# A change to a kernel

A Trainium2 kernel in Tile for eight cores. Each change is traced through the code before it is run; then its result is given, and at the end why.

## The inputs

From the reference program:

~~~python
kernel_name = 'mk_adj_preln_d1_adj_r2_12b02e'
~~~

The reference program's inputs, by name, type and shape, before any split over the cores:

~~~text
x: bfloat16 [8, 1024, 256]
adj: bfloat16 [8, 1024, 1024]
L0_gnn_W1: bfloat16 [512, 256]
L0_gnn_b1: bfloat16 [512]
L0_gnn_gamma: bfloat16 [512]
L0_gnn_beta: bfloat16 [512]
L0_gnn_W2: bfloat16 [256, 512]
L0_gnn_b2: bfloat16 [256]
~~~

## The kernel

This version passes the check below.

~~~python
from concourse import bass, mybir
import concourse.tile as tile
from concourse.masks import make_identity
from concourse.libnrt import get_dma_mask_from_physical, logical_to_physical_core_id, PhysicalAddress
F32 = mybir.dt.float32
BF16 = mybir.dt.bfloat16
I32 = mybir.dt.int32
ACT = mybir.ActivationFunctionType
OP = mybir.AluOpType
ENG = mybir.EngineType
MESH = ("core_a", "core_b", "hbm")
P = 128
KB = 8
D = 256
HID = 512
EPS = 1e-5
TINY = 1.1754944e-38
def input_shard_spec():
    return {"x": (MESH, None, None), "adj": (MESH, None, None)}
def kernel(tc, ins, outs):
    nc = tc.nc
    x, adj = ins["x"], ins["adj"]
    W1, b1 = ins["L0_gnn_W1"], ins["L0_gnn_b1"]
    gamma, beta = ins["L0_gnn_gamma"], ins["L0_gnn_beta"]
    W2, b2 = ins["L0_gnn_W2"], ins["L0_gnn_b2"]
    out = outs[0]
    out_v = out.rearrange("r (k p) d -> p r k d", p=P)
    pe, dve, act, pool = nc.tensor, nc.vector, nc.scalar, nc.gpsimd
    with (
        tc.sbuf_pool(name="sb", bufs=1) as sb,
        tc.sbuf_pool(name="wk", bufs=3) as wk,
        tc.psum_pool(name="ps", bufs=1) as ps,
    ):
        every = [sb.tile([P, 8, D], BF16, name=f"every{k}") for k in range(KB)]
        y = [sb.tile([P, D], BF16, name=f"y{k}") for k in range(KB)]
        x_sb = sb.tile([P, KB, D], BF16, name="x_sb")
        adj_sb = [sb.tile([P, KB, D], BF16, name=f"adj{q}") for q in range(4)]
        x_v = x[0].rearrange("(k p) d -> p k d", p=P)
        adj_v = adj[0].rearrange("(k p) e -> p k e", p=P)
        b1_sb = sb.tile([4, P], BF16, name="b1_sb")
        gamma_b = sb.tile([P, HID], BF16, name="gamma_b")
        w2_sb = sb.tile([P, 2, HID], BF16, name="w2_sb")
        wrow = sb.tile([P, 1024], BF16, name="wrow")
        beta_b = sb.tile([P, HID], BF16, name="beta_b")
        b2_b = sb.tile([P, D], BF16, name="b2_b")
        ident = sb.tile([P, P], BF16, name="ident")
        ones = sb.tile([P, 1], BF16, name="ones")
        epsc = sb.tile([P, 1], F32, name="epsc")
        junkw = sb.tile([P, 512], BF16, name="junkw")
        h_sb = sb.tile([P, KB, D + 8], BF16, name="h_sb")
        mv = sb.tile([P, KB, 2], F32, name="mv")
        rs = sb.tile([P, KB], F32, name="rs")
        nmr = sb.tile([P, KB], F32, name="nmr")
        H = sb.tile([P, KB, 1024], BF16, name="H")
        HT = sb.tile([P, KB, 1024], BF16, name="HT")
        deg = sb.tile([P, KB], F32, name="deg")
        Be = sb.tile([P, KB], F32, name="Be")
        m1 = sb.tile([P, KB, D], BF16, name="m1")
        Ds = sb.tile([P, KB], F32, name="Ds")
        Dr = sb.tile([P, KB], F32, name="Dr")
        Dn = sb.tile([P, KB], F32, name="Dn")
        Dnh = sb.tile([P, KB], BF16, name="Dnh")
        Dnb = sb.tile([P, 1024], F32, name="Dnb")
        Dc = sb.tile([P, 2, KB], F32, name="Dc")
        rows = sb.tile([1, 3, HID], BF16, name="rows")
        orow = sb.tile([1, P], BF16, name="orow")
        dprod = sb.tile([P, KB, 1024], BF16, name="dprod")
        nwmean = sb.tile([P, 2], F32, name="nwmean")
        vec = sb.tile([P, 4], F32, name="vec")
        w1t = sb.tile([P, 2, HID], BF16, name="w1t")
        w2g = sb.tile([P, 2, HID], BF16, name="w2g")
        w2n = sb.tile([P, 2, HID], BF16, name="w2n")
        wsum = sb.tile([P, 2], F32, name="wsum")
        w2c = sb.tile([P, 4, D], BF16, name="w2c")
        vcol = sb.tile([P, 2], F32, name="vcol")
        vch = sb.tile([P, 2], BF16, name="vch")
        v_b = sb.tile([P, D], F32, name="v_b")
        base = sb.tile([P, KB, D], F32, name="base")
        xb = sb.tile([P, KB, D], F32, name="xb")
        tT = sb.tile([P, 2, 1024], BF16, name="tT")
        rT = sb.tile([P, 4, 1024], BF16, name="rT")
        r2T = sb.tile([P, 4, 1024], BF16, name="r2T")
        xw2 = sb.tile([P, KB, D], BF16, name="xw2")
        mean = sb.tile([P, KB], F32, name="mean")
        var = sb.tile([P, KB], F32, name="var")
        rstd = sb.tile([P, KB], F32, name="rstd")
        m2 = sb.tile([P, KB, D], BF16, name="m2")
        Hb = lambda k, e: H[:, k, e * P : (e + 1) * P]
        b1c = lambda hb: vec[:, hb : hb + 1]
        def acc(shape, name, dt=F32):
            return ps.tile(shape, dt, name=name, tag="acc", bufs=6)
        def side(shape, name, dt=F32):
            return ps.tile(shape, dt, name=name, tag="side", bufs=2)
        def load(eng, t, src):
            eng.dma_start(out=t, in_=src)
        def bn(k):
            st = wk.tile([P, 6], F32, name="bst")
            dve.bn_stats(st[:], x_sb[:, k, :])
            return st
        def aggr(k, st):
            dve.bn_aggr(mv[:, k, :], st[:])
        def ln_root(lo, hi):
            act.activation(rs[:, lo:hi], mv[:, lo:hi, 1], ACT.Abs_reciprocal_sqrt, bias=epsc[:])
            pool.tensor_scalar(nmr[:, lo:hi], mv[:, lo:hi, 0], -1.0, None, OP.mult)
        def ln_coef(lo, hi):
            pool.tensor_tensor(nmr[:, lo:hi], nmr[:, lo:hi], rs[:, lo:hi], OP.mult)
        def norm_pool(k):
            pool.tensor_scalar(h_sb[:, k, 0:D], x_sb[:, k, :], rs[:, k : k + 1], nmr[:, k : k + 1], OP.mult, OP.add)
            pool.tensor_scalar(h_sb[:, k, 0:D], h_sb[:, k, 0:D], 0.0, None, OP.max)
        def norm_act(k):
            act.activation(h_sb[:, k, 0:D], x_sb[:, k, :], ACT.Relu, bias=nmr[:, k : k + 1], scale=rs[:, k : k + 1])
        def norm_dve(k):
            dve.tensor_scalar(h_sb[:, k, 0:D], x_sb[:, k, :], rs[:, k : k + 1], nmr[:, k : k + 1], OP.mult, OP.add)
            dve.tensor_scalar(h_sb[:, k, 0:D], h_sb[:, k, 0:D], 0.0, None, OP.max)
        def compare(q):
            dve.tensor_scalar(H[:, :, q * D : (q + 1) * D], adj_sb[q][:], 0.0, None, OP.not_equal)
        def transpose_load(g):
            c, e = g // 2 * 512, g % 2 * 4
            nc.sync.dma_start_transpose(out=HT[:, e : e + 4, c : c + 512], in_=adj[0, c : c + 512, e * P : (e + 4) * P])
        def transpose_compare(g):
            c, e = g // 2 * 512, g % 2 * 4
            dve.tensor_scalar(HT[:, e : e + 4, c : c + 512], HT[:, e : e + 4, c : c + 512], 0.0, None, OP.not_equal)
        sps = {}
        def s_mm(e, lo, hi):
            if lo == 0:
                sps[e] = acc([P, D + 1], "sp")
            for k in range(lo, hi):
                pe.matmul(sps[e][:], lhsT=Hb(k, e), rhs=h_sb[:, k, 0 : D + 1], start=k == 0, stop=k == KB - 1)
        def s_out(e):
            dve.tensor_scalar(deg[:, e : e + 1], sps[e][:, D : D + 1], 1.0, None, OP.max)
            dve.reciprocal(Be[:, e : e + 1], deg[:, e : e + 1])
            act.activation(m1[:, e, :], sps[e][:, 0:D], ACT.Copy, scale=Be[:, e : e + 1])
        def d_row(k):
            dve.scalar_tensor_tensor(dprod[:, k, :], H[:, k, :], 1.0, wrow[:], OP.mult, OP.mult, accum_out=Dc[:, 0, k : k + 1])
        def d_prod(eng, k, lo=0, hi=1024):
            eng.tensor_tensor(dprod[:, k, lo:hi], H[:, k, lo:hi], wrow[:, lo:hi], OP.mult)
        def d_sum(k, lo=0, hi=1024):
            act.activation(dprod[:, k, lo:hi], dprod[:, k, lo:hi], ACT.Copy, accum_out=Dc[:, lo // 512, k : k + 1])
        tps = {}
        def t_mm(ch, db, lo, hi):
            if lo == 0:
                tps[ch, db] = acc([P, 512], "tps")
            for e in range(lo, hi):
                pe.matmul(tps[ch, db][:], lhsT=m1[:, e, db * P : (db + 1) * P], rhs=HT[:, e, ch * 512 : (ch + 1) * 512], start=e == 0, stop=e == KB - 1)
        def t_out(ch, db):
            cs = slice(ch * 512, (ch + 1) * 512)
            dve.tensor_tensor(tT[:, db, cs], tps[ch, db][:], Dnb[:, cs], OP.mult)
        def dn_row(ch):
            dps = side([P, 512], "dps")
            for j in range(4):
                k = ch * 4 + j
                pe.matmul(dps[:, j * P : (j + 1) * P], lhsT=Dnh[:, k : k + 1].to_broadcast([P, P]), rhs=ident[:], start=j == 0, stop=j == 3)
            act.copy(Dnb[:, ch * 512 : (ch + 1) * 512], dps[:])
        def r_group(ch, hb):
            cs = slice(ch * 512, (ch + 1) * 512)
            rps = acc([P, 512], "rps")
            for db in range(2):
                pe.matmul(rps[:], lhsT=w1t[:, db, hb * P : (hb + 1) * P], rhs=tT[:, db, cs], start=db == 0, stop=db == 1)
            act.activation(rT[:, hb, cs], rps[:], ACT.Relu, bias=b1c(hb))
            dve.tensor_tensor(r2T[:, hb, cs], rT[:, hb, cs], rT[:, hb, cs], OP.mult)
        def stats(ch):
            ks = slice(ch * 4, ch * 4 + 4)
            stat = side([P, 2, 4], "stat")
            for q, src in ((0, rT), (1, r2T)):
                for j in range(4):
                    k = ch * 4 + j
                    for hb in range(4):
                        pe.matmul(stat[:, q, j : j + 1], lhsT=src[:, hb, k * P : (k + 1) * P], rhs=ones[:], start=q == 0 and j == 0 and hb == 0, stop=q == 1 and j == 3 and hb == 3)
            dve.tensor_scalar(mean[:, ks], stat[:, 0, :], 1.0 / HID, None, OP.mult)
            dve.tensor_tensor(var[:, ks], mean[:, ks], mean[:, ks], OP.mult)
            dve.scalar_tensor_tensor(var[:, ks], stat[:, 1, :], 1.0 / HID, var[:, ks], OP.mult, OP.subtract)
            dve.tensor_scalar(var[:, ks], var[:, ks], 0.0, None, OP.max)
            act.activation(rstd[:, ks], var[:, ks], ACT.Abs_reciprocal_sqrt, bias=epsc[:])
        def xw2_mm(k):
            xps = acc([P, D], "xps")
            for hb in range(4):
                pe.matmul(xps[:], lhsT=rT[:, hb, k * P : (k + 1) * P], rhs=w2c[:, hb, :], start=hb == 0, stop=hb == 3)
            return xps
        def xw2_out(k, xps):
            if k % 2 == 0:
                act.activation(xw2[:, k, :], xps[:], ACT.Copy, scale=rstd[:, k : k + 1])
            else:
                dve.tensor_scalar(xw2[:, k, :], xps[:], rstd[:, k : k + 1], None, OP.mult)
        mps = {}
        def m_mm(e, lo, hi):
            if lo == 0:
                mps[e] = (side if e == 1 else acc)([P, D], "mps")
            for k in range(lo, hi):
                pe.matmul(mps[e][:], lhsT=Hb(k, e), rhs=xw2[:, k, :], start=k == 0, stop=k == KB - 1)
        def m_out(e):
            dve.scalar_tensor_tensor(m2[:, e, :], mps[e][:], Be[:, e : e + 1], v_b[:], OP.mult, OP.add)
        with tc.manual_schedule(engines={ENG.SP, ENG.PE, ENG.DVE, ENG.Activation, ENG.Pool}):
            row = lambda v: v.rearrange("(o d) -> o d", o=1)
            load(nc.sync, x_sb[:, 0:2, :], x_v[:, 0:2, :])
            load(nc.sync, x_sb[:, 2:4, :], x_v[:, 2:4, :])
            load(nc.sync, adj_sb[0][:], adj_v[:, :, 0:D])
            load(nc.sync, x_sb[:, 4:8, :], x_v[:, 4:8, :])
            load(nc.sync, adj_sb[1][:], adj_v[:, :, D : 2 * D])
            load(nc.sync, rows[:, 0:2, :].rearrange("o a d -> o (a d)"), adj[0, 0:1, :])
            load(nc.sync, rows[:, 2, :], row(gamma))
            load(nc.sync, b1_sb[:], b1.rearrange("(a p) -> a p", p=P))
            for q in range(2, 4):
                load(nc.sync, adj_sb[q][:], adj_v[:, :, q * D : (q + 1) * D])
            transpose_load(0)
            transpose_load(1)
            load(nc.sync, w2_sb[:], W2.rearrange("(a p) d -> p a d", p=P))
            transpose_load(2)
            transpose_load(3)
            nc.sync.dma_start_transpose(out=w1t[:], in_=W1[:, :])
            load(nc.sync, beta_b[:], row(beta).to_broadcast([P, HID]))
            load(nc.sync, b2_b[:], row(b2).to_broadcast([P, D]))
            dve.memset(junkw[:], 0.0)
            dve.memset(epsc[:], EPS)
            act.activation(rstd[:, 0:1], epsc[:], ACT.Abs_reciprocal_sqrt, bias=epsc[:])
            dve.memset(orow[:], 1.0)
            make_identity(nc, ident[:])
            pool.memset(h_sb[:, :, D : D + 1], 1.0)
            pool.memset(ones[:], 1.0)
            pool.memset(Dc[:], 0.0)
            def warm(n):
                wps = side([P, 512], "wps")
                for i in range(n):
                    pe.matmul(wps[:], lhsT=junkw[:, 0:P], rhs=junkw[:], start=True, stop=True)
            warm(11)
            st = {}
            st[0], st[1] = bn(0), bn(1)
            aggr(0, st[0])
            aggr(1, st[1])
            ln_root(0, 2)
            st[2] = bn(2)
            ln_coef(0, 2)
            norm_act(0)
            st[3] = bn(3)
            aggr(2, st[2])
            aggr(3, st[3])
            ln_root(2, 4)
            norm_act(1)
            compare(0)
            ln_coef(2, 4)
            norm_act(2)
            norm_pool(3)
            st[4], st[5] = bn(4), bn(5)
            aggr(4, st[4])
            aggr(5, st[5])
            ln_root(4, 6)
            st[6] = bn(6)
            ln_coef(4, 6)
            norm_act(4)
            norm_pool(5)
            compare(1)
            st[7] = bn(7)
            aggr(6, st[6])
            aggr(7, st[7])
            ln_root(6, 8)
            ln_coef(6, 8)
            norm_act(6)
            norm_dve(7)
            for k in range(4):
                s_mm(0, k, k + 1)
                s_mm(1, k, k + 1)
            s_mm(2, 0, 4)
            s_mm(3, 0, 4)
            for i, dst in enumerate((wrow[:, 0:512], wrow[:, 512:1024], gamma_b[:])):
                bps = (acc if i == 2 else side)([P, 512], "bps")
                pe.matmul(bps[:], lhsT=orow[:], rhs=rows[:, i, :], start=True, stop=True)
                act.copy(dst, bps[:])
            vps = acc([P, 4], "vps", BF16)
            pe.transpose(vps[:], b1_sb[:], ident[0:4, 0:4])
            act.copy(vec[:], vps[:])
            for e in range(4):
                s_mm(e, 4, KB)
            for k in range(5, KB):
                d_prod(pool, k, 0, 512)
            compare(2)
            s_out(0)
            s_out(1)
            compare(3)
            s_out(2)
            s_out(3)
            for k in range(5, KB):
                d_prod(pool, k, 512, 1024)
            d_prod(pool, 4)
            for e in range(4, KB):
                s_mm(e, 0, KB)
            d_prod(dve, 2)
            transpose_compare(0)
            s_out(4)
            d_sum(2)
            d_prod(dve, 3)
            s_out(5)
            d_sum(3)
            for k in range(5, KB):
                d_sum(k, 0, 512)
            s_out(6)
            s_out(7)
            transpose_compare(1)
            d_row(0)
            d_row(1)
            for k in range(5, KB):
                d_sum(k, 512, 1024)
            d_sum(4)
            transpose_compare(2)
            dve.tensor_tensor(Ds[:], Dc[:, 0, :], Dc[:, 1, :], OP.add)
            dve.tensor_scalar(Dr[:], Ds[:], TINY, None, OP.max)
            dve.reciprocal(Dr[:], Dr[:])
            dve.scalar_tensor_tensor(Dn[:], Ds[:], 0.0, Dr[:], OP.is_gt, OP.mult)
            dve.tensor_copy(Dnh[:], Dn[:])
            transpose_compare(3)
            t_mm(0, 0, 0, 4)
            t_mm(0, 1, 0, 4)
            t_mm(0, 0, 4, 8)
            t_mm(0, 1, 4, 8)
            t_mm(1, 0, 0, 4)
            t_mm(1, 1, 0, 4)
            dn_row(0)
            t_out(0, 0)
            t_out(0, 1)
            dn_row(1)
            t_mm(1, 0, 4, 8)
            t_mm(1, 1, 4, 8)
            t_out(1, 0)
            t_out(1, 1)
            for a in range(2):
                pool.tensor_tensor(w2g[:, a, :], w2_sb[:, a, :], gamma_b[:], OP.mult)
                act.activation(w2n[:, a, :], w2g[:, a, :], ACT.Copy, accum_out=wsum[:, a : a + 1])
            act.mul(nwmean[:], wsum[:], -1.0 / HID)
            for a in range(2):
                act.activation(w2n[:, a, :], w2g[:, a, :], ACT.Identity, bias=nwmean[:, a : a + 1])
                nc.sync.dma_start_transpose(out=w2c[:, :, a * P : (a + 1) * P], in_=w2n[:, a, :])
            vprod = []
            for a in range(2):
                t = sb.tile([P, HID], F32, name=f"vprod{a}")
                pool.tensor_tensor(t[:], w2_sb[:, a, :], beta_b[:], OP.mult)
                vprod.append(t)
            pool.tensor_tensor(xb[:], x_sb[:], b2_b[:].unsqueeze(1).to_broadcast([P, KB, D]), OP.add)
            pool.tensor_tensor(base[:], xb[:], h_sb[:, :, 0:D], OP.add)
            for hb in range(4):
                r_group(0, hb)
            r_group(1, 0)
            r_group(1, 1)
            stats(0)
            r_group(1, 2)
            r_group(1, 3)
            for a in range(2):
                act.activation(vprod[a][:], vprod[a][:], ACT.Copy, accum_out=vcol[:, a : a + 1])
            act.copy(vch[:], vcol[:])
            for k in range(4):
                xw2_out(k, xw2_mm(k))
            stats(1)
            for k in range(4, 8):
                xw2_out(k, xw2_mm(k))
            m_mm(0, 0, 4)
            vps2 = side([P, D], "vps2")
            for a in range(2):
                pe.matmul(vps2[:, a * P : (a + 1) * P], lhsT=vch[:, a : a + 1].to_broadcast([P, P]), rhs=ident[:], start=a == 0, stop=a == 1)
            act.copy(v_b[:], vps2[:])
            m_mm(1, 0, 4)
            m_mm(2, 0, 4)
            for e in range(3):
                m_mm(e, 4, 8)
                m_out(e)
            for e in range(3, KB):
                m_mm(e, 0, KB)
                m_out(e)
            for k in range(KB):
                yps = acc([P, D], "yps")
                for e in range(KB):
                    pe.matmul(yps[:], lhsT=HT[:, e, k * P : (k + 1) * P], rhs=m2[:, e, :], start=e == 0, stop=e == KB - 1)
                dve.scalar_tensor_tensor(y[k][:], yps[:], Dn[:, k : k + 1], base[:, k, :], OP.mult, OP.add)
        with tc.collective(replica_groups=[list(range(8))], shared_outs=[t[:] for t in every], sems=KB) as cc:
            for arm in tc.SwitchCoreId([ENG.Pool, ENG.SP], n=256):
                rank = arm.logical % 8
                src = int(arm) % 128
                dst = logical_to_physical_core_id(arm.logical - rank, arm.node_id_4, trn_type="TRN2")
                if rank == 0:
                    cc.wait_entry_barrier(synchronizes=[t[:] for t in every])
                    inc = 0
                    for r in range(1, 8):
                        other = logical_to_physical_core_id(arm.logical + r, arm.node_id_4, trn_type="TRN2")
                        inc += get_dma_mask_from_physical(other, dst).bit_count()
                    for k in range(2):
                        nc.sync.dma_start(out=out_v[:, 0, k, :], in_=y[k][:])
                    for k in range(KB):
                        if k >= 2:
                            nc.sync.dma_start(out=out_v[:, 0, k, :], in_=y[k][:])
                        cc.wait_inc(cc.sems[k], inc, acquire=[every[k][:]])
                        nc.sync.dma_start(out=out_v[:, 1:8, k, :], in_=every[k][:, 1:8, :])
                else:
                    pa = PhysicalAddress.from_phys(dst, node_id=arm.node_id_4)
                    mask = get_dma_mask_from_physical(src, dst)
                    for k in range(KB):
                        cc.remote_dma(
                            every[k][:, rank, :], y[k][:], remote_sem=cc.sems[k],
                            pid=pa.pnc, routing_id=pa.rid, dma_engine_mask=mask,
                        )
~~~

## The check

Each version is built for the chip and then run in the instruction-level simulator with its race detector on. The run must end, and the outputs must be finite and agree with the reference within bounds. A version can fail by a data race, a semaphore race, a deadlock, NaN or inf, wrong values, a read of memory that it has not written, or a refusal by the build. The simulator fills memory that was never written with NaN and refuses most reads of bytes that still belong to an earlier tile. Tile gives a tile its slot at its first write; tiles of one tag take their slots in the order in which the code first writes them, while other ready work may be reordered; a deadlock over slots is found when the kernel is built.

## Change 1, to the kernel above

~~~diff
--- before.py
+++ after.py
@@ -104,9 +104,6 @@
             pool.tensor_scalar(nmr[:, lo:hi], mv[:, lo:hi, 0], -1.0, None, OP.mult)
         def ln_coef(lo, hi):
             pool.tensor_tensor(nmr[:, lo:hi], nmr[:, lo:hi], rs[:, lo:hi], OP.mult)
-        def norm_pool(k):
-            pool.tensor_scalar(h_sb[:, k, 0:D], x_sb[:, k, :], rs[:, k : k + 1], nmr[:, k : k + 1], OP.mult, OP.add)
-            pool.tensor_scalar(h_sb[:, k, 0:D], h_sb[:, k, 0:D], 0.0, None, OP.max)
         def norm_act(k):
             act.activation(h_sb[:, k, 0:D], x_sb[:, k, :], ACT.Relu, bias=nmr[:, k : k + 1], scale=rs[:, k : k + 1])
         def norm_dve(k):
@@ -227,39 +224,35 @@
             aggr(0, st[0])
             aggr(1, st[1])
             ln_root(0, 2)
-            st[2] = bn(2)
             ln_coef(0, 2)
             norm_act(0)
-            st[3] = bn(3)
+            st[2], st[3] = bn(2), bn(3)
             aggr(2, st[2])
             aggr(3, st[3])
             ln_root(2, 4)
+            ln_coef(2, 4)
             norm_act(1)
+            norm_act(2)
             compare(0)
-            ln_coef(2, 4)
-            norm_act(2)
-            norm_pool(3)
             st[4], st[5] = bn(4), bn(5)
+            norm_dve(3)
             aggr(4, st[4])
             aggr(5, st[5])
             ln_root(4, 6)
-            st[6] = bn(6)
             ln_coef(4, 6)
             norm_act(4)
-            norm_pool(5)
-            compare(1)
-            st[7] = bn(7)
+            st[6], st[7] = bn(6), bn(7)
             aggr(6, st[6])
             aggr(7, st[7])
             ln_root(6, 8)
             ln_coef(6, 8)
+            norm_act(5)
             norm_act(6)
+            compare(1)
             norm_dve(7)
-            for k in range(4):
+            for k in range(KB):
                 s_mm(0, k, k + 1)
                 s_mm(1, k, k + 1)
-            s_mm(2, 0, 4)
-            s_mm(3, 0, 4)
             for i, dst in enumerate((wrow[:, 0:512], wrow[:, 512:1024], gamma_b[:])):
                 bps = (acc if i == 2 else side)([P, 512], "bps")
                 pe.matmul(bps[:], lhsT=orow[:], rhs=rows[:, i, :], start=True, stop=True)
@@ -267,38 +260,36 @@
             vps = acc([P, 4], "vps", BF16)
             pe.transpose(vps[:], b1_sb[:], ident[0:4, 0:4])
             act.copy(vec[:], vps[:])
-            for e in range(4):
-                s_mm(e, 4, KB)
             for k in range(5, KB):
                 d_prod(pool, k, 0, 512)
-            compare(2)
+            for e in range(2, KB):
+                s_mm(e, 0, KB)
             s_out(0)
             s_out(1)
+            compare(2)
+            s_out(2)
             compare(3)
-            s_out(2)
             s_out(3)
+            d_sum(5, 0, 512)
             for k in range(5, KB):
                 d_prod(pool, k, 512, 1024)
-            d_prod(pool, 4)
-            for e in range(4, KB):
-                s_mm(e, 0, KB)
+            d_row(0)
+            s_out(4)
+            d_sum(6, 0, 512)
+            transpose_compare(0)
             d_prod(dve, 2)
-            transpose_compare(0)
-            s_out(4)
+            s_out(5)
+            d_sum(7, 0, 512)
+            d_row(1)
+            s_out(6)
             d_sum(2)
-            d_prod(dve, 3)
-            s_out(5)
-            d_sum(3)
-            for k in range(5, KB):
-                d_sum(k, 0, 512)
-            s_out(6)
             s_out(7)
+            d_sum(5, 512, 1024)
             transpose_compare(1)
-            d_row(0)
-            d_row(1)
-            for k in range(5, KB):
+            d_row(3)
+            d_row(4)
+            for k in range(6, KB):
                 d_sum(k, 512, 1024)
-            d_sum(4)
             transpose_compare(2)
             dve.tensor_tensor(Ds[:], Dc[:, 0, :], Dc[:, 1, :], OP.add)
             dve.tensor_scalar(Dr[:], Ds[:], TINY, None, OP.max)
~~~

### Trace

1. The diff, in order.
   - `norm_pool` is removed. It held two Pool ops on `h_sb` and had two callers, k = 3 and k = 5.
   - The statistics section is reordered: `bn`, `aggr`, `ln_coef`, `norm_*` and `compare(0)`/`compare(1)`. Row 3 moves to `norm_dve`, row 5 to `norm_act`. Touched: tag `bst` (3 slots), `mv`, `rs`, `nmr`, `h_sb`, H columns 0:512.
   - `s_mm(0)` and `s_mm(1)` now run k = 0..7 interleaved. `s_mm(2, 0, 4)`, `s_mm(3, 0, 4)` and the loop `s_mm(e, 4, KB)` go.
   - `for e in range(2, KB): s_mm(e, 0, KB)` is added after the first Pool products. The loop over e = 4..7 that stood after `compare(3)` goes. Touched: tag `acc` (6 PSUM slots), H, `h_sb`.
   - `compare(2)` and `compare(3)` move among the `s_out` calls. Touched: H columns 512:1024.
   - `d_prod`, `d_row`, `d_sum` and `transpose_compare` are redistributed: rows 3 and 4 become `d_row`. Touched: `dprod`, `Dc`, HT.

2. Does anything still need `norm_pool`? Its callers `norm_pool(3)` and `norm_pool(5)` are both removed. `norm_dve(3)` writes `h_sb[:, 3, 0:256]` and `norm_act(5)` writes `h_sb[:, 5, 0:256]`. All rows are covered: act 0, 1, 2, 4, 5, 6 and dve 3, 7. The operands are SBUF tiles of at most 128 partitions with [P, 1] scalars, the same forms already used for other rows.

3. Are the coefficients written before each norm? `ln_root(2, 4)` follows `aggr(2)` and `aggr(3)`, and `ln_coef(2, 4)` comes before `norm_act(1)`, `norm_act(2)` and `norm_dve(3)`. `norm_act(4)` comes after `ln_coef(4, 6)`, and `norm_act(5)` later still. `norm_act(6)` and `norm_dve(7)` come after `ln_coef(6, 8)`. Every read follows its write in the code, so the tracked dependencies order them across engines.

4. Can the three `bst` slots stall? The first writes run st0, st1, st2, st3 and so on. st3 needs one release; `aggr(0, st[0])` stands earlier on the same engine. st4 and st5 follow `aggr(2)` and `aggr(3)`; st6 and st7 follow `aggr(4)` and `aggr(5)`. At most two are live, so there is no cycle.

5. The `acc` slots: six. First writes in order are sp0, sp1, the third `bps`, `vps`, sp2, sp3, then sp4, sp5, sp6, sp7. The first six fill the tag. sp4 and sp5 need two releases; `act.copy(dst, bps[:])` for gamma and `act.copy(vec[:], vps[:])` supply them, or the readers in `s_out(0)` and `s_out(1)` do. sp6 and sp7 take the other pair.
   Could PE at sp6 wait on work that waits on PE? `s_out(0)` and `s_out(1)` read sp0 and sp1, whose matmuls k = 0..7 are earlier on PE. On DVE they stand behind `compare(1)` and `norm_dve(7)`, on Activation behind the copies. None of these needs sp6. Both `s_out` calls stand before `compare(2)`, so a `compare(2)` that waits for the PE reads of H does not hold back the releases. No slot deadlock follows.

6. Who writes the H bytes that the new `s_mm` loop reads? `Hb = lambda k, e: H[:, k, e * P : (e + 1) * P]`, and `compare(q)` writes `H[:, :, q * D : (q + 1) * D]` with D = 256.
   - e = 0, 1: columns 0:256, written by `compare(0)`, earlier.
   - e = 2, 3: columns 256:512, written by `compare(1)`, which stands before `norm_dve(7)`, earlier.
   - e = 4: `H[:, 0, 512:640]` at k = 0, up to `H[:, 7, 512:640]` at k = 7. The writer is `compare(2)`, columns 512:768.
   - e = 5: columns 640:768, also `compare(2)`.
   - e = 6, 7: columns 768:1024, written by `compare(3)`.

7. Where do `compare(2)` and `compare(3)` stand? The new order is the `d_prod(pool, k, 0, 512)` loop, then `for e in range(2, KB): s_mm(e, 0, KB)`, then `s_out(0)`, `s_out(1)`, `compare(2)`, `s_out(2)`, `compare(3)`. The loop reaches e = 4..7 before either compare. Before the change, the matmuls for e = 4..7 stood after both compares.

8. Might another line write H columns 512:1024 earlier? H is created by `sb.tile([P, KB, 1024], BF16, name="H")` with no memset. The adjacency loads go to `adj_sb`, and the transposes go to HT. The only writer of H is `compare`. So nothing has written these columns when the code records the reads.

9. Might reordering rescue it? Dependencies come from the order in which accesses are recorded. A read recorded before a write makes that write wait for the read, so `compare(2)` is ordered behind the matmuls of e = 4 and 5. The dependency is thus turned around: PE reads first with certainty. H is a one-slot tile that no earlier tile occupied by name, so the bytes are NaN fill or refused bytes. The first read is the stationary operand of `pe.matmul(sps[4][:], lhsT=Hb(0, 4), ...)`.

10. The remaining places. `d_prod(pool, k, 512, 1024)` stands after `compare(3)`, and `d_sum(5, 0, 512)` after its product. `d_row(0)`, `d_row(1)`, `d_row(3)`, `d_row(4)` and `d_prod(dve, 2)` read full rows of H after `compare(3)`. Each row gets its sums: 0, 1, 3, 4 by `d_row`, 2 by `d_sum(2)`, and 5..7 by two halves each into `Dc[:, 0, k]` and `Dc[:, 1, k]`. `Dc` was zeroed, so unused halves add 0. These hold.

11. Weighing. Slots and coefficients close. The matmuls for e = 4..7 read H columns 512:1024 before their only writers, on every schedule. It is no race, because the tracker orders the read before the write. NaN in sp4 would be the consequence, but the read of unwritten memory is met first. The forecast is a read of memory that was never written.

Verdict before the run: it reads memory that it has not written, or goes out of bounds (chance of passing: 3 in 100).

### Result

The version read memory that it had not written, or went out of bounds.

~~~text
concourse.bass_interp.WorkerFailure: Worker process crashed during simulation: 1 (exit code 1), 2 (exit code 1), 3 (exit code 1), 4 (exit code 1), 5 (exit code 1), 6 (exit code 1), 7 (exit code 1), 8 (exit code 1)
Worker 1 raised RuntimeError: Attempt to read data for sbuf tensor H_138 (id: 41) accessed memory that's uninitialized
(The other workers' errors are in this exception's `raised`, and on stderr.)
~~~

## Trying a fix

Steps 6 to 9 found it: worker 1's uninitialized `H_138` (id 41) is the tile `H`, whose columns 512:1024 the `range(2, KB)` loop reads at e = 4..7 before `compare(2)` and `compare(3)`. Only those four groups must follow `compare(3)`; e = 2 and 3 may stay.

~~~diff
--- before.py
+++ after.py
@@ -263,5 +263,5 @@
             for k in range(5, KB):
                 d_prod(pool, k, 0, 512)
-            for e in range(2, KB):
+            for e in range(2, 4):
                 s_mm(e, 0, KB)
             s_out(0)
@@ -270,4 +270,6 @@
             s_out(2)
             compare(3)
+            for e in range(4, KB):
+                s_mm(e, 0, KB)
             s_out(3)
             d_sum(5, 0, 512)
~~~

Every `s_mm` group now follows the compare that writes its columns. The six `acc` slots are filled by sp0, sp1, the gamma `bps`, `vps`, sp2 and sp3; sp4 to sp7 need four releases, supplied by the two Activation copies and `s_out(0)`, `s_out(1)`, none of which waits for sp4. The `Dc` terms still cover eight rows once. A second hidden fault in the reordered sums is the small remaining risk. Chance of passing: 93 in 100.

The patched version passed the check.

The pass confirms that recording the reads of `H` after their writes clears the fault, and the check found no second one; the patched version was not run on a chip. The patch cures it and leaves PE's order as it was, giving up only the single loop. "Only those four groups must follow `compare(3)`" is false for e = 4 and 5: they need only `compare(2)`, and could stand right after it.

## Why change 1 failed

The deciding rule is the check's: a matmul's read of an SBUF tile, as of `H` here, needs an earlier write. Tile takes dependencies in traced order, so a read written ahead of its only writer gets nothing to wait for, and the writer waits for it instead. Before the change, the loop for e = 4..7 stood after both `compare(2)` and `compare(3)`.

On a chip (not run) the code's order would be the same: the matmuls would multiply whatever bytes SBUF held, and m1 for e = 4..7 would be wrong.

The trace in hindsight. The forecast was right. Steps 6 to 8 decided it. Step 8's "The adjacency loads go to `adj_sb`" is false for one load: `adj[0, 0:1, :]` goes to `rows`. Its "the transposes go to HT" is true only of the transposes of `adj`: `w1t` and `w2c` are filled by transposes too. None of these writes H, so the step's conclusion stands.

Step 5 holds: before sp4 the tag holds sp0, sp1, the third `bps`, `vps`, sp2 and sp3. sp4 to sp7 need four releases, and the two copies with `s_out(0)` and `s_out(1)` supply exactly four. The failing run reached simulation, so its build found no slot deadlock, and the patched version passed with the same order of first writes.

Step 9's choice between "NaN fill or refused bytes" is settled: the simulator refused the read as uninitialized.

To carry over. When a change merges or hoists a loop that reads slices of a tile, map the slice of each trip to the op that writes it, and check that this write stands earlier in the code, since Tile takes dependencies in traced order.
